# A change to a kernel

A Trainium2 kernel in raw Bass. Each change is traced through the code before it is run; then its result is given, and at the end why.

## The inputs

From the reference program:

~~~python
kernel_name = 'mk_conv_preact_d1_conv_nchw64_bc1bca'
_drawn_inputs = setup_inputs
def setup_inputs(seed: int = 0):
    np.random.seed(seed)
    _w = jnp.asarray
    def _rec_inputs():
        import jax
        import jax.numpy as jnp
        _gk = jax.random.key(seed)
        x = -7.109e-05 + 0.9999 * jax.random.normal(jax.random.fold_in(_gk, 1), (16, 64, 256, 256), jnp.float32)
        return x
    x = _rec_inputs()
    def _L0_conv_setup():
        import jax, jax.numpy as jnp
        import numpy as np
        EPS = 1e-08
        QMAX = 127.0
        def _act_quant(x):
            xc = jnp.clip(x, -8.0, 8.0)
            s = jnp.maximum(jnp.max(jnp.abs(jax.lax.stop_gradient(xc))), EPS) / QMAX
            x_int = jnp.clip(jnp.round(xc / s), -QMAX, QMAX)
            return xc + jax.lax.stop_gradient(x_int * s - xc)
        def _weight_quant(w):
            s = jnp.maximum(jnp.mean(jnp.abs(w), axis=(1, 2, 3), keepdims=True), EPS)
            w_q = jnp.clip(jnp.round(w / s), -1.0, 1.0)
            return w + jax.lax.stop_gradient(w_q * s - w)
        key = jax.random.key(seed)
        k1, k2 = jax.random.split(key)
        x = jax.random.normal(k1, (16, 64, 256, 256), dtype=jnp.float32)
        w = jax.random.normal(k2, (64, 64, 1, 1), dtype=jnp.float32) * np.sqrt(2.0 / 64.0)
        return {'x': x, 'weight': w}
    _L0_conv_all = _L0_conv_setup()
    _L0_conv_in = {k: v for k, v in _L0_conv_all.items() if k in ('weight', )}
    del _L0_conv_all
    return {
        "x": x,
        "L0_conv_weight": _L0_conv_in["weight"],
    }
def setup_inputs(seed=0):
    import zlib
    import numpy as np
    out = dict(_drawn_inputs(seed))
    spreads = {}
    factors = {}
    for name, (base, spread) in spreads.items():
        noise = np.random.default_rng([zlib.crc32(name.encode()), seed]).standard_normal(out[name].shape)
        drawn = base * np.exp(spread * noise) if base else spread * noise
        out[name] = jnp.asarray(drawn.astype(out[name].dtype))
    for name, factor in factors.items():
        out[name] = (out[name] * factor).astype(out[name].dtype)
    return out
~~~

## The kernel

This version passes the check below. Lines that stand in the diff are not repeated here, as marked.

~~~python
from contextlib import ExitStack
import concourse.bass as bass
from concourse import mybir
ALU = mybir.AluOpType
ACT = mybir.ActivationFunctionType
AX_X = mybir.AxisListType.X
F32 = mybir.dt.float32
BF16 = mybir.dt.bfloat16
P = 128
COLS = 4096
HALF = COLS // 2
KEPT = 4
RING1 = 7
# ... lines 14 to 55 stand in the diff
            return ctx.enter_context(nc.sbuf_tensor(name, shape, dt))
        def sem(name):
            return ctx.enter_context(nc.semaphore(name))
        ring = sb("ring", [P, SLOTS, COLS])
        halves = ring[:, :, :].rearrange("p s (h f) -> p (s h) f", h=2)
        levels = sb("levels", [P, 2, HALF])
        ints = sb("ints", [P, 2, HALF], BF16)
        kept_squares = levels[:, 0, :]
        act_junk = [ints[:, 0, b * 1024:(b + 1) * 1024] for b in range(2)]
        dve_junk = [ints[:, 1, b * SUM_DVE:(b + 1) * SUM_DVE] for b in range(2)]
# ... lines 66 to 79 stand in the diff
        row_stats = sb("row_stats", [P, 2, TILES])
        act_affine = sb("act_affine", [P, 2, TILES])
        tile_affine = sb("tile_affine", [P, 2, 2, 1])
        out_scale = sb("out_scale", [P, 1])
# ... lines 84 to 90 stand in the diff
        def small(cols):
# ... lines 92 to 130 stand in the diff
        part_made = sem("part_made")
        mean_made = sem("mean_made")
        mean_kept = sem("mean_kept")
        squared = sem("squared")
        maxed = sem("maxed")
        var_made = sem("var_made")
        var_kept = sem("var_kept")
# ... lines 138 to 143 stand in the diff
        quant_ready = sem("quant_ready")
        vec_step = sem("vec_step")
        loaded = [sem(f"loaded{s}") for s in range(SLOTS)]
        tile_affine_set = sem("tile_affine_set")
        scaled = sem("scaled")
        round_done = sem("round_done")
        clip_done = sem("clip_done")
        multiplied = sem("multiplied")
        combined = sem("combined")
        kept_stored = [sem(f"kept_stored{c}") for c in range(KEPT)]
        stored = [sem(f"stored{s}") for s in range(SLOTS)]
        def slot1(i):
            return (i + SHIFT) % RING1
# ... lines 157 to 263 stand in the diff
            act.wait_ge(var_kept, 1)
            nc.scalar.activation(std, var_eps, ACT.Sqrt).then_inc(std_guess, 1)
            act.wait_ge(peak_spread, 1)
            nc.scalar.activation(amax[:, 0:1], peak_ps, ACT.Sqrt).then_inc(amax_guess, 1)
            act.wait_ge(quant_ready, 1)
            def store(t, c):
                s = slot2(t, c)
                done = kept_stored[c] if isinstance(t, int) and t == 0 and c < KEPT else stored[s]
                act.wait_ge(combined, t * (2 * TC) + 2 * (c + 1))
# ... lines 273 to 280 stand in the diff
                    s = slot2(t, c)
                    if isinstance(t, int) and t == 0 and c < KEPT:
                        act.wait_ge(kept_loaded[c], 16)
                    else:
                        act.wait_ge(loaded[s], 16 * uses2(t, c))
                    for h in range(2):
                        if not (isinstance(t, int) and t == 0 and c == 0):
                            act.wait_ge(round_done, t * (2 * TC) + (2 * c + h - 1))
                        nc.scalar.activation(levels[:, h, :], halves[:, 2 * s + h, :], ACT.Identity,
                                             bias=tile_affine[:, a, 1, :],
# ... lines 291 to 300 stand in the diff
        def _(dve):
            steps = [0]
            def then(instruction):
# ... lines 304 to 386 stand in the diff
            half_rstd = group_stats[:, 1, :]
            dve.wait_ge(std_guess, 1)
            then(nc.vector.reciprocal(work[:, 0, :], std))
# ... lines 390 to 409 stand in the diff
            then(nc.vector.tensor_tensor(amax[:, 3:4], amax[:, 2:3], amax[:, 0:1], ALU.add))
            then(nc.vector.reciprocal(amax[:, 4:5], amax[:, 3:4]))
            then(nc.vector.tensor_scalar(amax[:, 5:6], amax[:, 4:5], 4.0 * QMAX, None, ALU.mult))
            then(nc.vector.tensor_scalar(act_affine[:, 0, :], row_stats[:, 1, :], amax[:, 5:6], None, ALU.mult))
            then(nc.vector.tensor_tensor(act_affine[:, 1, :], act_affine[:, 0, :], row_stats[:, 0, :], ALU.mult))
            nc.vector.tensor_scalar(out_scale[:, :], amax[:, 3:4], 0.5 / QMAX, w_small[:, 1:2],
                                    ALU.mult, ALU.mult).then_inc(quant_ready, 1)
            dve.wait_ge(quant_ready, 1)
            def quantise(h, u):
                dve.wait_ge(scaled, u + 1)
                nc.vector.tensor_scalar(ints[:, h, :], levels[:, h, :], ROUND, -ROUND,
                                        ALU.add, ALU.add).then_inc(round_done, 1)
                dve.wait_ge(round_done, u + 1)
                nc.vector.tensor_scalar(ints[:, h, :], ints[:, h, :], QMAX, -QMAX,
                                        ALU.min, ALU.max).then_inc(clip_done, 1)
            def combine(s, h, u):
                dve.wait_ge(multiplied, u + 1)
                part = halves[:, 2 * s + h, :]
                nc.vector.scalar_tensor_tensor(part, product[:, h, :], out_scale[:, :], part,
                                               ALU.mult, ALU.add).then_inc(combined, 1)
            quantise(0, 0)
            def row_tile(t, last=False):
                for c in range(TC):
                    for h in range(2):
                        u = t * (2 * TC) + (2 * c + h)
                        if not (last and c + 1 == TC and h == 1):
# ... lines 436 to 484 stand in the diff
            pe.wait_ge(quant_ready, 1)
            def row_tile(t):
                for c in range(TC):
                    for h in range(2):
                        u = t * (2 * TC) + (2 * c + h)
                        pe.wait_ge(clip_done, u + 1)
                        if not (isinstance(t, int) and t == 0 and c == 0):
                            pe.wait_ge(combined, u - 1)
                        for n in range(HALF // BANK):
                            mm = pe.matmul(product[:, h, n * BANK:(n + 1) * BANK], w_lhsT[:, :],
                                           ints[:, h, n * BANK:(n + 1) * BANK], start=True, stop=True)
                        mm.then_inc(multiplied, 1)
            row_tile(0)
            with pe.Fori(1, TILES) as t:
                row_tile(t)
_INS = ['x', 'L0_conv_weight']
_OUTS = [((16, 64, 256, 256), 'float32')]
def kernel(**inputs):
    import numpy as _np
    import concourse.bacc as _bacc
    from concourse import mybir as _mybir
    from concourse.bass_utils import run_bass_kernel_spmd as _run
    nc = _bacc.Bacc("TRN2", target_bir_lowering=False, num_devices=1)
    arrays, args = {}, []
    for name in _INS:
        a = _np.ascontiguousarray(inputs[name])
        arrays[f"in_{name}_dram"] = a
        args.append(nc.dram_tensor(f"in_{name}_dram", a.shape, _mybir.dt.from_np(a.dtype), kind="ExternalInput").ap())
    for i, (shape, dtype) in enumerate(_OUTS):
        dt = _mybir.dt.from_np(_np.dtype(dtype))
        args.append(nc.dram_tensor(f"out_{i}_dram", shape, dt, kind="ExternalOutput").ap())
    preact_quant_conv_kernel(nc, *args)
    r = _run(nc, [arrays], core_ids=[0])
    return r.results[0]["out_0_dram"]
~~~

## The check

Each version is built for the chip and then run in the instruction-level simulator with its race detector on. The run must end, and the outputs must be finite and agree with the reference within bounds. A version can fail by a data race, a semaphore race, a deadlock, NaN or inf, wrong values, a read of memory that it has not written, or a refusal by the build. The simulator fills memory that was never written with NaN and refuses most reads of bytes that still belong to an earlier tile.

## Change 1, to the kernel above

~~~diff
--- before.py
+++ after.py
@@ -14,42 +14,43 @@
 RING2 = 8
 SLOTS = RING1 + KEPT
 TURN = 2 * RING1
+PRE = 8
 BANK = 512
-R = 8
 GROUPS_NORM = 32
 GN_EPS = 1e-5
 QUANT_EPS = 1e-8
 QMAX = 127.0
 CLIP = 8.0
 ROUND = 1.5 * 2**23
+SUM_PE = 5 * BANK
 SUM_DVE = BANK
+SUM_ACT = COLS - SUM_PE - SUM_DVE
 def preact_quant_conv_kernel(nc: bass.Bass, x: bass.AP, weight: bass.AP, out: bass.AP):
     B, C, H, W = x.shape
     PIX = H * W
     CO = weight.shape[0]
     assert CO == C and 2 * C == P
-    CH_G = C // GROUPS_NORM
-    group_size = CH_G * PIX
-    Q = P // R
-    CLASSES = R // CH_G
-    GP = P // CLASSES
-    CHUNKS = B * C // R
-    TILES = B * C // P
-    TC = PIX // COLS
-    SHORT = (PIX - KEPT * COLS) // Q
-    TURNS = (CHUNKS - TC) // TURN
-    SHIFT = (-(CHUNKS - RING1)) % RING1
+    group_size = C // GROUPS_NORM * PIX
+    TILES = B
+    TC = C * PIX // (P * COLS)
+    CHUNKS = TILES * TC
+    N1 = CHUNKS - TC
+    REST = TC - KEPT
+    USES = REST + N1
+    TURNS = (N1 - PRE) // TURN
+    SHIFT = (-(USES - RING1)) % RING1
     EARLY = SLOTS + KEPT
-    assert PIX // Q == COLS and TC * R == P and TILES * TC == CHUNKS
-    assert TC + TURNS * TURN == CHUNKS and TURNS == 2 * KEPT and EARLY < TC and TC == 2 * RING2
-    def sum_split(cols):
-        by_pe = {COLS: 5 * BANK, SHORT: 4 * BANK}[cols]
-        return by_pe, cols - by_pe - SUM_DVE
-    x_2d = x.rearrange("b c h w -> (b c) (h w)")
-    x_first = x_2d[0:P, KEPT * COLS:PIX].rearrange("(k r) (q f) -> k q r f", r=R, q=Q)
-    x_groups = x_2d.rearrange("(k r) (q f) -> k q r f", r=R, q=Q)
-    x_rows = x_2d.rearrange("(t p) (c f) -> t c p f", p=P, f=COLS)
-    out_rows = out.rearrange("b c h w -> (b c) (h w)").rearrange("(t p) (c f) -> t c p f", p=P, f=COLS)
+    GC = P // (group_size // COLS)
+    BLOCK1 = P // GC
+    BLOCK2 = BLOCK1 // TC
+    OWN = P // TC
+    assert GC == 4 and BLOCK1 == 32 and BLOCK2 == 4 and OWN == GC * BLOCK2
+    assert PRE + TURNS * TURN == N1 and TURNS * HALF == KEPT * COLS
+    assert TC < EARLY <= 2 * TC and TC == RING2 and REST <= RING1
+    flat = x.rearrange("b c h w -> (b c h w)")
+    x_chunks = flat.rearrange("(k p f) -> k p f", p=P, f=COLS)
+    x_rows = flat.rearrange("(t p c f) -> t c p f", p=P, c=TC, f=COLS)
+    out_rows = out.rearrange("b c h w -> (b c h w)").rearrange("(t p c f) -> t c p f", p=P, c=TC, f=COLS)
     w_rows = weight.rearrange("o i a b -> o (i a b)")
     with ExitStack() as ctx:
         def sb(name, shape, dt=F32):
@@ -66,14 +67,13 @@
         pair_junk = ints[:, 1, :]
         act_sums = sb("act_sums", [P, 2])
         dve_sums = sb("dve_sums", [P, 2])
-        kept_sums = sb("kept_sums", [P, KEPT])
-        kept_sq_sums = sb("kept_sq_sums", [P, 2 * KEPT])
-        kept_sq_maxs = sb("kept_sq_maxs", [P, 2 * KEPT])
-        kept_row = sb("kept_row", [P, 4])
-        kept_table = sb("kept_table", [P, TC])
-        group_stats = sb("group_stats", [P, 2, CHUNKS])
-        square_sums = sb("square_sums", [P, CHUNKS])
-        square_maxs = sb("square_maxs", [P, CHUNKS])
+        first_sums = sb("first_sums", [P, TC])
+        first_sum = sb("first_sum", [P, 1])
+        first_sq_sums = sb("first_sq_sums", [P, REST + TURNS])
+        first_sq_maxs = sb("first_sq_maxs", [P, REST + TURNS])
+        group_stats = sb("group_stats", [P, 2, N1 + 1])
+        square_sums = sb("square_sums", [P, N1 + 1])
+        square_maxs = sb("square_maxs", [P, N1 + 1])
         largest = sb("largest", [P, 1])
         peak = sb("peak", [1, 2])
         amax = sb("amax", [P, 8])
@@ -84,7 +84,9 @@
         w_small = sb("w_small", [P, 4])
         w_lhsT = sb("w_lhsT", [P, P], BF16)
         ident = sb("ident", [P, P])
-        neg_mean_of = sb("neg_mean_of", [P, P])
+        neg_mean1 = sb("neg_mean1", [P, P])
+        neg_mean2 = sb("neg_mean2", [P, P])
+        pick = sb("pick", [P, P])
         ones_row = sb("ones_row", [1, P])
         own_chunk = sb("own_chunk", [P, TC])
         bench, taken = levels[:, 1, :], [0]
@@ -92,39 +94,44 @@
             taken[0] += cols
             assert taken[0] <= HALF
             return bench[:, taken[0] - cols:taken[0]]
-        w_wide = small(P)
-        w_below = small(P)
+        w_dup = small(C)
+        w_below = small(C)
+        w_half = small(C // 2).bitcast(BF16)
         w_tern = small(P // 2).bitcast(BF16)
         ident_bf = small(P // 2).bitcast(BF16)
-        class_at = small(Q * CLASSES)
-        in_class = small(CLASSES)
-        var_eps = small(CHUNKS)
-        std = small(CHUNKS)
-        work = small(2 * CHUNKS).rearrange("p (s n) -> p s n", s=2)
-        by_row = small(2 * CHUNKS).rearrange("p (s t k) -> p s t k", s=2, t=TILES)
-        kept_work = small(TC)
+        in_block1 = small(P // BLOCK1)
+        in_block2 = small(P // BLOCK2)
+        heads1 = small(P // BLOCK1)
+        parity = small(2)
+        var_eps = small(N1 + 1)
+        std = small(N1 + 1)
+        work = small(2 * (N1 + 1)).rearrange("p (s n) -> p s n", s=2)
+        by_row = small(2 * N1).rearrange("p (s t k) -> p s t k", s=2, k=TC)
         product = ctx.enter_context(nc.psum_tensor("product", [P, 2, HALF], F32))
         banks = product[:, :, :].rearrange("p h (b n) -> p (h b) n", n=BANK)
         parts_ps = [banks[:, b, 0:SUM_DVE] for b in range(2)]
         means_ps = [banks[:, 2 + b, 0:1] for b in range(2)]
         w_ps = banks[:, 4, 0:P]
-        var_ps = banks[:, 5, 0:CHUNKS]
+        picked_ps = banks[:, 4, 0:2 * (N1 + 1)]
+        first_mean_ps = banks[:, 5, 0:1]
+        var_ps = banks[:, 5, 0:N1 + 1]
         row_ps = banks[0:1, 6, 0:P]
         peak_ps = banks[:, 7, 0:1]
-        w_cleared = sem("w_cleared")
         w_loaded = sem("w_loaded")
         filled = sem("filled")
         masked = sem("masked")
         masks_ready = sem("masks_ready")
-        consts_ready = sem("consts_ready")
+        ident_ready = sem("ident_ready")
+        matrices_ready = sem("matrices_ready")
         w_tern_ready = sem("w_tern_ready")
         w_transposed = sem("w_transposed")
         w_lhsT_ready = sem("w_lhsT_ready")
         kept_loaded = [sem(f"kept_loaded{c}") for c in range(KEPT)]
-        kept_summed = sem("kept_summed")
-        kept_means = sem("kept_means")
+        first_summed = sem("first_summed")
+        first_mean_made = sem("first_mean_made")
+        first_mean_kept = sem("first_mean_kept")
         kept_squared = sem("kept_squared")
-        kept_merged = sem("kept_merged")
+        first_merged = sem("first_merged")
         grouped = [sem(f"grouped{s}") for s in range(RING1)]
         act_summed = sem("act_summed")
         dve_summed = sem("dve_summed")
@@ -138,6 +145,7 @@
         std_guess = sem("std_guess")
         rows_maxed = sem("rows_maxed")
         row_turned = sem("row_turned")
+        picked = sem("picked")
         peak_kept = sem("peak_kept")
         peak_spread = sem("peak_spread")
         amax_guess = sem("amax_guess")
@@ -157,107 +165,112 @@
         def loads1(i, t):
             first = [k for k in range(RING1) if slot1(k) == slot1(i)][0]
             return t * (16 * TURN // RING1) + 16 * ((i - first) // RING1 + 1)
-        def cols1(i):
-            return SHORT if i < TC else COLS
         def slot2(t, c):
-            if isinstance(t, int) and t == 0 and c < EARLY:
-                return RING1 + c if c < KEPT else c - KEPT
-            return (c - EARLY + TC) % RING2
+            if isinstance(t, int) and t * TC + c < EARLY:
+                m = t * TC + c
+                return RING1 + m if m < KEPT else m - KEPT
+            return (c - EARLY + 2 * TC) % RING2
         def uses2(t, c):
-            if isinstance(t, int) and t == 0 and c < EARLY:
+            if isinstance(t, int) and t * TC + c < EARLY:
                 return 1
-            return t * (TC // RING2) + ((c - EARLY) // RING2 + 2)
+            return t + ((c - EARLY) // RING2 + 2)
         block = ctx.enter_context(nc.Block())
         @block.sync
         def _(sp):
             for c in range(KEPT):
                 sp.dma_start(ring[:, RING1 + c, :], x_rows[0, c]).then_inc(kept_loaded[c], 16)
-            def load1(i, t):
-                s = slot1(i)
-                k = t * TURN + i
-                src = x_first[i] if i < TC else x_groups[k]
+            for i in range(REST):
+                sp.dma_start(ring[:, slot1(i), :], x_rows[0, KEPT + i]).then_inc(grouped[slot1(i)], 16)
+            def load1(g, t):
+                i = REST + g
                 if i >= RING1:
                     sp.wait_ge(maxed, t * TURN + (i - RING1 + 1))
-                sp.dma_start(ring[:, s, 0:cols1(i)], src).then_inc(grouped[s], 16)
-            for i in range(TC):
-                load1(i, 0)
+                sp.dma_start(ring[:, slot1(i), :], x_chunks[t * TURN + (TC + g)]).then_inc(grouped[slot1(i)], 16)
+            for g in range(PRE):
+                load1(g, 0)
             with sp.Fori(0, TURNS) as t:
-                for i in range(TC, TC + TURN):
-                    load1(i, t)
+                for g in range(PRE, PRE + TURN):
+                    load1(g, t)
             def load2(t, c):
                 s = slot2(t, c)
-                first = isinstance(t, int) and t == 0
-                if first and c < SLOTS:
-                    sp.wait_ge(maxed, CHUNKS - SLOTS + c + 1)
-                elif first and c < EARLY:
-                    sp.wait_ge(kept_stored[c - SLOTS], 16)
+                m = t * TC + c
+                if isinstance(t, int) and m < SLOTS:
+                    sp.wait_ge(maxed, USES - SLOTS + m + 1)
+                elif isinstance(t, int) and m < EARLY:
+                    sp.wait_ge(kept_stored[m - SLOTS], 16)
                 else:
                     sp.wait_ge(stored[s], 16 * (uses2(t, c) - 1))
                 sp.dma_start(ring[:, s, :], x_rows[t, c]).then_inc(loaded[s], 16)
             for c in range(KEPT, TC):
                 load2(0, c)
-            with sp.Fori(1, TILES) as t:
+            for c in range(TC):
+                load2(1, c)
+            with sp.Fori(2, TILES) as t:
                 for c in range(TC):
                     load2(t, c)
             for c in range(KEPT):
                 sp.wait_ge(kept_stored[c], 16)
             for s in range(SLOTS):
-                last = max(n for n in range(KEPT, CHUNKS) if slot2(n // TC, n % TC) == s)
+                last = max(m for m in range(KEPT, CHUNKS) if slot2(m // TC, m % TC) == s)
                 sp.wait_ge(stored[s], 16 * uses2(last // TC, last % TC))
         @block.gpsimd
         def _(pool):
-            pool.memset(w_wide, 0.0).then_inc(w_cleared, 1)
             pool.memset(own_chunk[:, :], 1.0).then_inc(filled, 1)
-            pool.memset(class_at, 1.0).then_inc(filled, 1)
+            pool.memset(in_block1, 1.0).then_inc(filled, 1)
+            pool.memset(in_block2, 1.0).then_inc(filled, 1)
+            pool.memset(heads1, 0.0).then_inc(filled, 1)
             pool.memset(ident[:, :], 0.0).then_inc(filled, 1)
             pool.memset(ident_bf, 0.0).then_inc(filled, 1)
-            pool.wait_ge(filled, 4)
-            per_class = class_at.rearrange("p (q j) -> p q j", j=CLASSES)
-            tables = [(own_chunk[:, :], [[R, TC]], R), (per_class, [[R, Q], [CH_G, CLASSES]], CH_G)]
-            for table, steps, width in tables:
+            pool.wait_ge(filled, 6)
+            for m, width, n in ((ident[:, :], 1, P), (ident_bf, 1, P), (heads1, BLOCK1, P // BLOCK1)):
+                pool.affine_select(out=m, in_=m, compare_op=ALU.not_equal, fill=1.0, base=0,
+                                   pattern=[[-width, n]], channel_multiplier=1).then_inc(ident_ready, 1)
+            tables = [(own_chunk[:, :], OWN), (in_block1, BLOCK1), (in_block2, BLOCK2)]
+            for table, width in tables:
                 pool.affine_select(out=table, in_=table, compare_op=ALU.is_ge, fill=0.0, base=0,
-                                   pattern=[[-a, n] for a, n in steps], channel_multiplier=1).then_inc(masked, 1)
-            pool.wait_ge(masked, 2)
-            for table, steps, width in tables:
+                                   pattern=[[-width, P // width]], channel_multiplier=1).then_inc(masked, 1)
+            pool.wait_ge(masked, 3)
+            for table, width in tables:
                 pool.affine_select(out=table, in_=table, compare_op=ALU.is_ge, fill=0.0, base=width - 1,
-                                   pattern=steps, channel_multiplier=-1).then_inc(masks_ready, 1)
-            for m in (ident[:, :], ident_bf):
-                pool.affine_select(out=m, in_=m, compare_op=ALU.not_equal, fill=1.0, base=0,
-                                   pattern=[[-1, P]], channel_multiplier=1).then_inc(consts_ready, 1)
-        CONSTS = 2 + 2
+                                   pattern=[[width, P // width]], channel_multiplier=-1).then_inc(masks_ready, 1)
         @block.scalar
         def _(act):
-            act.wait_ge(w_cleared, 1)
-            for b in range(2):
-                rows = slice(b * C, (b + 1) * C)
-                act.dma_start(w_wide[rows, rows], w_rows).then_inc(w_loaded, 16)
-            def sums(i, t):
-                cols, share = cols1(i), sum_split(cols1(i))[1]
+            for h in range(2):
+                act.dma_start(w_dup[h:P:2, :], w_rows).then_inc(w_loaded, 16)
+            def sums(g, t):
+                i = REST + g
                 act.wait_ge(grouped[slot1(i)], loads1(i, t))
-                nc.scalar.activation(act_junk[i % 2][:, 0:share], ring[:, slot1(i), cols - share:cols], ACT.Copy,
-                                     accum_out=act_sums[:, i % 2:i % 2 + 1]).then_inc(act_summed, 1)
-            def squares(i, t):
-                k = t * TURN + i
-                chunk = ring[:, slot1(i), 0:cols1(i)]
+                nc.scalar.activation(act_junk[g % 2][:, 0:SUM_ACT], ring[:, slot1(i), COLS - SUM_ACT:COLS], ACT.Copy,
+                                     accum_out=act_sums[:, g % 2:g % 2 + 1]).then_inc(act_summed, 1)
+            def squares(g, t):
+                k = t * TURN + g
+                chunk = ring[:, slot1(REST + g), :]
                 act.wait_ge(mean_kept, k + 1)
                 nc.scalar.activation(chunk, chunk, ACT.Square, bias=group_stats[:, 0, bass.ds(k, 1)],
                                      accum_out=square_sums[:, bass.ds(k, 1)]).then_inc(squared, 1)
+            def squares_of_rest(i):
+                chunk = ring[:, slot1(i), :]
+                act.wait_ge(first_mean_kept, 1)
+                nc.scalar.activation(chunk, chunk, ACT.Square, bias=group_stats[:, 0, N1:N1 + 1],
+                                     accum_out=first_sq_sums[:, i:i + 1]).then_inc(squared, 1)
             def squares_of_kept(t):
-                act.wait_ge(kept_means, 1)
                 nc.scalar.activation(kept_squares, halves[:, bass.ds(t + 2 * RING1, 1), :], ACT.Square,
-                                     bias=kept_row[:, 1:2],
-                                     accum_out=kept_sq_sums[:, bass.ds(t, 1)]).then_inc(kept_squared, 1)
+                                     bias=group_stats[:, 0, N1:N1 + 1],
+                                     accum_out=first_sq_sums[:, bass.ds(t + REST, 1)]).then_inc(kept_squared, 1)
             def turn(t, last=False):
-                for i in range(TC, TC + TURN):
-                    if not (last and i + 1 == TC + TURN):
-                        sums(i + 1, t)
-                    squares(i, t)
-                    if i == TC + 1:
+                for g in range(PRE, PRE + TURN):
+                    if not (last and g + 1 == PRE + TURN):
+                        sums(g + 1, t)
+                    squares(g, t)
+                    if g == PRE + 1:
                         squares_of_kept(t)
-            sums(0, 0)
-            for i in range(TC):
-                sums(i + 1, 0)
-                squares(i, 0)
+            for i in range(REST):
+                squares_of_rest(i)
+                if i == 1:
+                    sums(0, 0)
+            for g in range(PRE):
+                sums(g + 1, 0)
+                squares(g, 0)
             with act.Fori(0, TURNS - 1) as t:
                 turn(t)
             turn(TURNS - 1, last=True)
@@ -273,8 +286,8 @@
                 act.dma_start(out_rows[t, c], ring[:, s, :]).then_inc(done, 16)
             def row_tile(t):
                 for c in range(TC):
-                    a = c // RING2
-                    if c % RING2 == 0:
+                    a = c // (TC // 2)
+                    if c % (TC // 2) == 0:
                         nc.scalar.activation(tile_affine[:, a, :, :], act_affine[:, :, bass.ds(t, 1)],
                                              ACT.Copy).then_inc(tile_affine_set, 1)
                         act.wait_ge(tile_affine_set, t * 2 + (a + 1))
@@ -291,10 +304,12 @@
                                              scale=tile_affine[:, a, 0, :]).then_inc(scaled, 1)
                     if c > 0:
                         store(t, c - 1)
-                    elif not isinstance(t, int):
+                    elif not (isinstance(t, int) and t == 0):
                         store(t - 1, TC - 1)
             row_tile(0)
-            with act.Fori(1, TILES) as t:
+            row_tile(1)
+            store(1, TC - 1)
+            with act.Fori(2, TILES) as t:
                 row_tile(t)
             store(TILES - 1, TC - 1)
         @block.vector
@@ -304,83 +319,96 @@
                 steps[0] += 1
                 instruction.then_inc(vec_step, 1)
                 dve.wait_ge(vec_step, steps[0])
-            nc.vector.memset(ones_row[:, :], 1.0).then_inc(consts_ready, 1)
-            dve.wait_ge(masks_ready, 2)
-            then(nc.vector.tensor_reduce(in_class, class_at.rearrange("p (q j) -> p j q", j=CLASSES), AX_X, ALU.add))
-            nc.vector.tensor_scalar(neg_mean_of[:, :].rearrange("p (q j e) -> p q j e", q=Q, j=CLASSES),
-                                    in_class.rearrange("p (q j e) -> p q j e", q=1, e=1)
-                                    .broadcast_to([P, Q, CLASSES, CH_G]),
-                                    -1.0 / group_size, None, ALU.mult).then_inc(consts_ready, 1)
+            nc.vector.memset(ones_row[:, :], 1.0).then_inc(matrices_ready, 1)
+            dve.wait_ge(ident_ready, 3)
+            nc.vector.tensor_scalar(pick[:, :].rearrange("p (k j e) -> p k j e", k=TC, j=GC),
+                                    heads1.rearrange("p (k j e) -> p k j e", k=1, e=1)
+                                    .broadcast_to([P, TC, GC, BLOCK2]),
+                                    1.0, None, ALU.mult).then_inc(matrices_ready, 1)
+            then(nc.vector.tensor_reduce(parity, ident[:, :].rearrange("p (i h) -> p h i", h=2), AX_X, ALU.add))
+            dve.wait_ge(masks_ready, 3)
+            for m, table, width in ((neg_mean1, in_block1, BLOCK1), (neg_mean2, in_block2, BLOCK2)):
+                nc.vector.tensor_scalar(m[:, :].rearrange("p (q e) -> p q e", e=width),
+                                        table.rearrange("p (q e) -> p q e", e=1).broadcast_to([P, P // width, width]),
+                                        -1.0 / group_size, None, ALU.mult).then_inc(matrices_ready, 1)
             dve.wait_ge(w_loaded, 32)
-            then(nc.vector.tensor_reduce(w_small[:, 0:1], w_wide, AX_X, ALU.add, apply_absolute_value=True))
+            then(nc.vector.tensor_reduce(w_small[:, 0:1], w_dup, AX_X, ALU.add, apply_absolute_value=True))
             then(nc.vector.tensor_scalar(w_small[:, 1:2], w_small[:, 0:1], 1.0 / C, QUANT_EPS, ALU.mult, ALU.max))
             then(nc.vector.tensor_scalar(w_small[:, 2:3], w_small[:, 1:2], 0.5, None, ALU.mult))
             then(nc.vector.tensor_scalar(w_small[:, 3:4], w_small[:, 1:2], -0.5, None, ALU.mult))
-            then(nc.vector.tensor_scalar(w_below, w_wide, w_small[:, 3:4], None, ALU.is_lt))
-            nc.vector.scalar_tensor_tensor(w_tern, w_wide, w_small[:, 2:3], w_below,
-                                           ALU.is_gt, ALU.subtract).then_inc(w_tern_ready, 1)
+            then(nc.vector.tensor_scalar(w_below, w_dup, w_small[:, 3:4], None, ALU.is_lt))
+            then(nc.vector.scalar_tensor_tensor(w_half, w_dup, w_small[:, 2:3], w_below, ALU.is_gt, ALU.subtract))
+            nc.vector.tensor_tensor(w_tern.rearrange("p (i h) -> p i h", h=2),
+                                    w_half.rearrange("p (i h) -> p i h", h=1).broadcast_to([P, C, 2]),
+                                    parity.rearrange("p (i h) -> p i h", i=1).broadcast_to([P, C, 2]),
+                                    ALU.mult).then_inc(w_tern_ready, 1)
             dve.wait_ge(w_transposed, 1)
             nc.vector.tensor_copy(w_lhsT[:, :], w_ps).then_inc(w_lhsT_ready, 1)
-            for c in range(KEPT):
-                dve.wait_ge(kept_loaded[c], 16)
-                then(nc.vector.scalar_tensor_tensor(pair_junk, halves[:, 2 * (RING1 + c), :], 0.0,
-                                                    halves[:, 2 * (RING1 + c) + 1, :], ALU.add, ALU.add,
-                                                    accum_out=kept_sums[:, c:c + 1]))
-            then(nc.vector.tensor_reduce(kept_row[:, 0:1], kept_sums[:, :], AX_X, ALU.add))
-            nc.vector.tensor_scalar(kept_table[:, :], own_chunk[:, :], kept_row[:, 0:1], None,
-                                    ALU.mult).then_inc(kept_summed, 1)
-            def sums(i, t):
-                by_pe = sum_split(cols1(i))[0]
-                dve.wait_ge(part_made, t * TURN + (i + 1))
-                nc.vector.scalar_tensor_tensor(dve_junk[i % 2], parts_ps[i % 2], -float(group_size // GP),
-                                               ring[:, slot1(i), by_pe:by_pe + SUM_DVE], ALU.mult, ALU.add,
-                                               accum_out=dve_sums[:, i % 2:i % 2 + 1]).then_inc(dve_summed, 1)
-            def keep_mean(i, t):
-                k = t * TURN + i
+            for c in range(TC):
+                if c < KEPT:
+                    s = RING1 + c
+                    dve.wait_ge(kept_loaded[c], 16)
+                else:
+                    s = slot1(c - KEPT)
+                    dve.wait_ge(grouped[s], loads1(c - KEPT, 0))
+                then(nc.vector.scalar_tensor_tensor(pair_junk, halves[:, 2 * s, :], 0.0, halves[:, 2 * s + 1, :],
+                                                    ALU.add, ALU.add, accum_out=first_sums[:, c:c + 1]))
+            nc.vector.tensor_reduce(first_sum[:, :], first_sums[:, :], AX_X, ALU.add).then_inc(first_summed, 1)
+            dve.wait_ge(first_mean_made, 1)
+            nc.vector.tensor_copy(group_stats[:, 0, N1:N1 + 1], first_mean_ps).then_inc(first_mean_kept, 1)
+            def sums(g, t):
+                dve.wait_ge(part_made, t * TURN + (g + 1))
+                nc.vector.scalar_tensor_tensor(dve_junk[g % 2], parts_ps[g % 2], -float(group_size // BLOCK1),
+                                               ring[:, slot1(REST + g), SUM_PE:SUM_PE + SUM_DVE], ALU.mult, ALU.add,
+                                               accum_out=dve_sums[:, g % 2:g % 2 + 1]).then_inc(dve_summed, 1)
+            def keep_mean(g, t):
+                k = t * TURN + g
                 dve.wait_ge(mean_made, k + 1)
-                nc.vector.tensor_copy(group_stats[:, 0, bass.ds(k, 1)], means_ps[i % 2]).then_inc(mean_kept, 1)
-            def maxima(i, t):
-                k = t * TURN + i
-                dve.wait_ge(squared, k + 1)
-                nc.vector.tensor_reduce(square_maxs[:, bass.ds(k, 1)], ring[:, slot1(i), 0:cols1(i)], AX_X,
+                nc.vector.tensor_copy(group_stats[:, 0, bass.ds(k, 1)], means_ps[g % 2]).then_inc(mean_kept, 1)
+            def maxima(g, t):
+                k = t * TURN + g
+                dve.wait_ge(squared, k + (REST + 1))
+                nc.vector.tensor_reduce(square_maxs[:, bass.ds(k, 1)], ring[:, slot1(REST + g), :], AX_X,
+                                        ALU.max).then_inc(maxed, 1)
+            def maxima_of_rest(i):
+                dve.wait_ge(squared, i + 1)
+                nc.vector.tensor_reduce(first_sq_maxs[:, i:i + 1], ring[:, slot1(i), :], AX_X,
                                         ALU.max).then_inc(maxed, 1)
             def maxima_of_kept(t):
                 dve.wait_ge(kept_squared, t + 1)
-                return nc.vector.tensor_reduce(kept_sq_maxs[:, bass.ds(t, 1)], kept_squares, AX_X, ALU.max)
-            def merge_kept():
-                then(nc.vector.tensor_reduce(kept_row[:, 2:3], kept_sq_sums[:, :], AX_X, ALU.add))
-                nc.vector.scalar_tensor_tensor(square_sums[:, 0:TC], own_chunk[:, :], kept_row[:, 2:3],
-                                               square_sums[:, 0:TC], ALU.mult, ALU.add).then_inc(kept_merged, 1)
-                then(nc.vector.tensor_reduce(kept_row[:, 3:4], kept_sq_maxs[:, :], AX_X, ALU.max))
-                then(nc.vector.scalar_tensor_tensor(square_maxs[:, 0:TC], own_chunk[:, :], kept_row[:, 3:4],
-                                                    square_maxs[:, 0:TC], ALU.mult, ALU.max))
+                return nc.vector.tensor_reduce(first_sq_maxs[:, bass.ds(t + REST, 1)], kept_squares, AX_X, ALU.max)
+            def merge_first():
+                nc.vector.tensor_reduce(square_sums[:, N1:N1 + 1], first_sq_sums[:, :], AX_X,
+                                        ALU.add).then_inc(first_merged, 1)
+                then(nc.vector.tensor_reduce(square_maxs[:, N1:N1 + 1], first_sq_maxs[:, :], AX_X, ALU.max))
             def turn(t, last=False):
-                for i in range(TC, TC + TURN):
-                    if not (last and i + 2 >= TC + TURN):
-                        sums(i + 2, t)
-                    if not (last and i + 1 >= TC + TURN):
-                        keep_mean(i + 1, t)
+                for g in range(PRE, PRE + TURN):
+                    if not (last and g + 2 >= PRE + TURN):
+                        sums(g + 2, t)
+                    if not (last and g + 1 >= PRE + TURN):
+                        keep_mean(g + 1, t)
                     else:
                         dve.wait_ge(var_made, 1)
                         nc.vector.tensor_scalar(var_eps, var_ps, -1.0, GN_EPS,
                                                 ALU.mult, ALU.add).then_inc(var_kept, 1)
-                    maxima(i, t)
-                    if i == TC + 1:
+                    maxima(g, t)
+                    if g == PRE + 1:
                         if last:
                             then(maxima_of_kept(t))
-                            merge_kept()
+                            merge_first()
                         else:
                             maxima_of_kept(t)
+            maxima_of_rest(0)
             sums(0, 0)
+            maxima_of_rest(1)
             sums(1, 0)
+            maxima_of_rest(2)
             keep_mean(0, 0)
-            for i in range(TC):
-                sums(i + 2, 0)
-                keep_mean(i + 1, 0)
-                maxima(i, 0)
-            dve.wait_ge(mean_kept, TC)
-            then(nc.vector.tensor_tensor(kept_work, own_chunk[:, :], group_stats[:, 0, 0:TC], ALU.mult))
-            nc.vector.tensor_reduce(kept_row[:, 1:2], kept_work, AX_X, ALU.add).then_inc(kept_means, 1)
+            maxima_of_rest(3)
+            for g in range(PRE):
+                sums(g + 2, 0)
+                keep_mean(g + 1, 0)
+                maxima(g, 0)
             with dve.Fori(0, TURNS - 1) as t:
                 turn(t)
             turn(TURNS - 1, last=True)
@@ -390,20 +418,22 @@
             then(nc.vector.tensor_tensor(work[:, 1, :], work[:, 0, :], var_eps, ALU.mult))
             then(nc.vector.tensor_tensor(work[:, 0, :], work[:, 1, :], std, ALU.add))
             then(nc.vector.reciprocal(half_rstd, work[:, 0, :]))
-            dve.wait_ge(maxed, CHUNKS)
+            dve.wait_ge(maxed, USES)
             then(nc.vector.tensor_tensor(work[:, 0, :], square_maxs[:, :], half_rstd, ALU.mult))
             then(nc.vector.tensor_tensor(work[:, 1, :], work[:, 0, :], half_rstd, ALU.mult))
             nc.vector.tensor_reduce(largest[:, :], work[:, 1, :], AX_X, ALU.max).then_inc(rows_maxed, 1)
-            own = own_chunk[:, :].rearrange("p (t k) -> p t k", t=1).broadcast_to([P, TILES, TC])
-            stats = group_stats[:, :, :].rearrange("p s (t k) -> p s t k", k=TC)
-            for i in range(2):
-                then(nc.vector.tensor_tensor(by_row[:, i, :, :], stats[:, i, :, :], own, ALU.mult))
-            then(nc.vector.tensor_reduce(row_stats[:, :, :], by_row, AX_X, ALU.add))
             dve.wait_ge(row_turned, 1)
             then(nc.vector.tensor_reduce(peak[:, 0:1], row_ps, AX_X, ALU.max))
             then(nc.vector.tensor_scalar(peak[:, 0:1], peak[:, 0:1], 4.0, CLIP * CLIP, ALU.mult, ALU.min))
             nc.vector.tensor_scalar(peak[:, 1:2], peak[:, 0:1], QUANT_EPS * QUANT_EPS, None,
                                     ALU.max).then_inc(peak_kept, 1)
+            own = own_chunk[:, :].rearrange("p (t k) -> p t k", t=1).broadcast_to([P, TILES - 1, TC])
+            dve.wait_ge(picked, 1)
+            for i in range(2):
+                at = picked_ps[:, i * (N1 + 1):i * (N1 + 1) + N1].rearrange("p (t k) -> p t k", k=TC)
+                then(nc.vector.tensor_tensor(by_row[:, i, :, :], at, own, ALU.mult))
+            then(nc.vector.tensor_reduce(row_stats[:, :, 1:TILES], by_row, AX_X, ALU.add))
+            then(nc.vector.tensor_copy(row_stats[:, :, 0:1], group_stats[:, :, N1:N1 + 1]))
             dve.wait_ge(amax_guess, 1)
             then(nc.vector.reciprocal(amax[:, 1:2], amax[:, 0:1]))
             then(nc.vector.tensor_tensor(amax[:, 2:3], amax[:, 1:2], peak_ps, ALU.mult))
@@ -436,49 +466,51 @@
                             quantise(1 - h, u + 1)
                         combine(slot2(t, c), h, u)
             row_tile(0)
-            with dve.Fori(1, TILES - 1) as t:
+            row_tile(1)
+            with dve.Fori(2, TILES - 1) as t:
                 row_tile(t)
             row_tile(TILES - 1, last=True)
         @block.tensor
         def _(pe):
-            pe.wait_ge(consts_ready, CONSTS)
+            pe.wait_ge(matrices_ready, 4)
             pe.wait_ge(w_tern_ready, 1)
             pe.matmul(w_ps, w_tern, ident_bf, start=True, stop=True).then_inc(w_transposed, 1)
-            def part(i, t):
-                by_pe = sum_split(cols1(i))[0]
+            def part(g, t):
+                i = REST + g
                 pe.wait_ge(grouped[slot1(i)], loads1(i, t))
-                for n in range(by_pe // BANK):
-                    mm = pe.matmul(parts_ps[i % 2], neg_mean_of[:, :], ring[:, slot1(i), n * BANK:(n + 1) * BANK],
-                                   start=(n == 0), stop=(n + 1 == by_pe // BANK))
+                for n in range(SUM_PE // BANK):
+                    mm = pe.matmul(parts_ps[g % 2], neg_mean1[:, :], ring[:, slot1(i), n * BANK:(n + 1) * BANK],
+                                   start=(n == 0), stop=(n + 1 == SUM_PE // BANK))
                 mm.then_inc(part_made, 1)
-            def mean(i, t):
-                pe.wait_ge(dve_summed, t * TURN + (i + 1))
-                pe.matmul(means_ps[i % 2], neg_mean_of[:, :], dve_sums[:, i % 2:i % 2 + 1], start=True, stop=False)
-                if i < TC:
-                    if i == 0:
-                        pe.wait_ge(kept_summed, 1)
-                    pe.matmul(means_ps[i % 2], neg_mean_of[:, :], kept_table[:, i:i + 1], start=False, stop=False)
-                pe.wait_ge(act_summed, t * TURN + (i + 1))
-                pe.matmul(means_ps[i % 2], neg_mean_of[:, :], act_sums[:, i % 2:i % 2 + 1],
+            def mean(g, t):
+                pe.wait_ge(dve_summed, t * TURN + (g + 1))
+                pe.matmul(means_ps[g % 2], neg_mean1[:, :], dve_sums[:, g % 2:g % 2 + 1], start=True, stop=False)
+                pe.wait_ge(act_summed, t * TURN + (g + 1))
+                pe.matmul(means_ps[g % 2], neg_mean1[:, :], act_sums[:, g % 2:g % 2 + 1],
                           start=False, stop=True).then_inc(mean_made, 1)
             def turn(t, last=False):
-                for i in range(TC, TC + TURN):
-                    mean(i, t)
-                    if not (last and i + 2 >= TC + TURN):
-                        part(i + 2, t)
+                for g in range(PRE, PRE + TURN):
+                    mean(g, t)
+                    if not (last and g + 2 >= PRE + TURN):
+                        part(g + 2, t)
+            pe.wait_ge(first_summed, 1)
+            pe.matmul(first_mean_ps, neg_mean2[:, :], first_sum[:, :], start=True, stop=True).then_inc(first_mean_made, 1)
             part(0, 0)
             part(1, 0)
-            for i in range(TC):
-                mean(i, 0)
-                part(i + 2, 0)
+            for g in range(PRE):
+                mean(g, 0)
+                part(g + 2, 0)
             with pe.Fori(0, TURNS - 1) as t:
                 turn(t)
             turn(TURNS - 1, last=True)
-            pe.wait_ge(kept_merged, 1)
-            pe.wait_ge(squared, CHUNKS)
-            pe.matmul(var_ps, neg_mean_of[:, :], square_sums[:, :], start=True, stop=True).then_inc(var_made, 1)
+            pe.wait_ge(first_merged, 1)
+            pe.matmul(var_ps[:, N1:N1 + 1], neg_mean2[:, :], square_sums[:, N1:N1 + 1], start=True, stop=True)
+            pe.wait_ge(squared, USES)
+            pe.matmul(var_ps[:, 0:N1], neg_mean1[:, :], square_sums[:, 0:N1], start=True, stop=True).then_inc(var_made, 1)
             pe.wait_ge(rows_maxed, 1)
             pe.matmul(row_ps, largest[:, :], ident[:, :], start=True, stop=True).then_inc(row_turned, 1)
+            pe.matmul(picked_ps, pick[:, :], group_stats[:, :, :].rearrange("p s n -> p (s n)"),
+                      start=True, stop=True).then_inc(picked, 1)
             pe.wait_ge(peak_kept, 1)
             pe.matmul(peak_ps, ones_row[:, :], peak[:, 1:2], start=True, stop=True).then_inc(peak_spread, 1)
             pe.wait_ge(w_lhsT_ready, 1)
~~~

### Trace

1. Hunks in diff order, without judgement.
 - Constants: TC=8, TILES=16, CHUNKS=128, N1=120, REST=4, USES=124, TURNS=8, SHIFT=2, EARLY=15.
 - Buffers: `first_*` statistics, `group_stats` of 121 columns, `neg_mean1`, `neg_mean2`, `pick`, and bench tables.
 - PSUM: `picked_ps` in bank 4, `first_mean_ps` and `var_ps` in bank 5. Semaphores `ident_ready`, `matrices_ready`, `first_*`, `picked`.
 - `slot2`, `uses2` and the SP loads: tile 1 becomes static and the loop starts at 2.
 - Pool masks; ACT weight loads, sums and squares; ACT row tiles, with an added `store(1, TC-1)`.
 - DVE masks, weights, statistics and picked rows; DVE row tiles peel tile 1. PE mean, variance and pick matmuls.

2. Space. Ring 180224 + levels 16384 + ints 8192 = 204800 bytes. The small tensors come to about 5268: statistics 2084, scalars and affine tables 336, `w_lhsT` 256, five 512-byte matrices 2560, `own_chunk` 32. The total is about 210068, against about 212992 usable (208 KiB, the Trainium skill's SBUF page). The bench takes 64+64+32+64+64+4+32+4+2+121+121+242+240 = 1054 of 2048 columns. It fits.

3. Are the masks right? `filled` receives six memsets and is waited at 6; `masked`, `masks_ready` and `ident_ready` each reach 3. `in_block1` is 1 where p//32==q, `in_block2` where p//4==q, and `heads1` where p==32j. `matrices_ready` gets ones_row, pick and two means, 4 as PE waits. `ident_bf` reaches PE through DVE's `ident_ready` wait and `w_tern_ready`. Closed.

4. Weights. `w_dup[h:P:2, :]` fills all 128 rows by two DMAs, and DVE waits 32. `parity[p,h]` is 1 if p%2==h, so `w_tern` is nonzero only for equal pixel halves. That agrees with `x_rows`, where partition p holds half p%2 of channel p//2. The map is correct.

5. Ring 1 counts. Use i sits in slot (i+2)%7. Rest uses are 0..3 and g=0 is use 4, so load g=3 (use 7) waits `maxed`≥1, raised by `maxima_of_rest(0)`. In a middle trip, t=3, g=10 is use 56 and waits 42+8=50, the maximum of use 49. The last use is 123. ACT's `squared` reaches 4+120=124=USES, and `maxima` waits k+5. ACT's in-place squares of the rest wait `first_mean_kept`, which follows every DVE pair sum. Nothing is overwritten early.

6. Can the opening deadlock? DVE goes rest 0, sums 0, rest 1, sums 1, rest 2, mean 0, rest 3. ACT goes rest 0, rest 1, sums 0, rest 2, rest 3, sums 1, square 0. PE gives part 0, part 1, mean 0, part 2. Mean 0 needs dve_summed 1 and act_summed 1, both issued earlier. The ending runs `merge_first` at g=9 of turn 7, before the `var_made` wait at g=21. No cycle.

7. PSUM. `part(g+2)` follows `mean(g)`, which waited for DVE's read of that bank. `mean(g+2)` needs `dve_summed` g+3, issued after `keep_mean(g)`. The two `var_ps` matmuls share bank 5 and each uses start=True; the Trainium skill (PSUM page) says that clears bits, not data, so the finished column survives. The one increment is on the second, and matmuls complete in program order. `picked_ps` reuses bank 4 long after the `w_lhsT` copy. Closed.

8. Values. For layout 1, part × -(4096) gives S/32, which 32 partitions restore to S. For image 0, `neg_mean2` sums four partitions. Picked row m=16k+4j+e takes partition 32j, `own_chunk` chooses k=m//16, and column n belongs to image 1+n//8. Row 0 of `row_stats` comes from column N1. The arithmetic holds.

9. Ring 2 slots. With m=8t+c, m=4..14 use slots 0..10. m=15 uses slot (7-15+16)%8=0 as use 2; t=2,c=0 uses slot 1 as use 2; m=23 uses slot 0 as use 3; m=31 uses slot 0 as use 4. m=4 waits `maxed`≥118 and use 117 was in slot 0; m=10 waits 124. m=11..14 wait `kept_stored`. The formulas agree.

10. Who stores m=15, and how often? The condition at c=0 is now `elif not (isinstance(t, int) and t == 0): store(t - 1, TC - 1)`. Trace ACT: `row_tile(0)` stores m=0..6. `row_tile(1)` at c=0 stores (0,7), then (1,0)..(1,6). The next line `store(1, TC-1)` stores m=15. Then `act.Fori(2, TILES)` begins with t=2 and c=0, where t is not an int, so it executes `store(t - 1, TC - 1)`, again m=15 in slot 0. For t=3 it stores m=23 once, and the final `store(TILES - 1, TC - 1)` is single. Exactly one store is doubled.

11. Does anything make the repeat harmless? `stored[0]` gets 16 from m=4, 32 from the first m=15 store, and 48 from the second. SP's load of m=23 waits 16*(3-1)=32, so the first copy can release it. It then writes ring slot 0 while the second copy may still read that slot. The wait before the second store is `combined`≥32, already met, and no line orders it with SP's load. Both copies also write `out_rows[1, 7]` with no `stored[0]` wait between them. The Trainium skill's DMA page says two DMAs on one queue are not ordered in completion.

12. Does the extra count persist? The load of m=31 waits 16*(4-1)=48. The value should first arrive with the store of m=23, but the duplicate supplies it. SP can then load m=31 into slot 0 while ACT reads, DVE combines or the store drains m=23. This is a second unordered write of the same slot. SP's last wait on slot 0 is also reached a store early.

13. Semaphore view: the two m=15 stores can be in flight together, so a wait for 32 can be met by a mixture of their increments. That is a real rival report, with the same root. The memory conflicts exist even if the increments are taken in queue order.

14. The statistics and layout changes close. The doubled store of m=15 is on every schedule, first leaving unordered accesses to output tile (1,7) and ring slot 0, then the early load of m=31. The forecast is a data race, with a semaphore race as the second candidate.

Verdict before the run: it fails with a data race (chance of passing: 4 in 100).

### Result

The version deadlocked.

~~~text
DeadlockException: Deadlock detected!
simulate(): machine quiescent with 8 timeline(s) still parked — deadlock:
  Core 0: ACT waits for DVE, DVE waits for ACT.
  The program has branches, so an instruction said to be still to come may never run.
  Core 0: ACT is stuck at I-764 (DMACopy, kernel.py:286): combined (Sem159) is 31 and must be >= 32. DVE I-1590 (TensorScalarPtr, kernel.py:458) would add 1, but comes 2 instructions after I-1586, where DVE is stuck; 32 more instructions would add to it.
  Core 0: DVE is stuck at I-1586 (TensorScalarPtr, kernel.py:450): scaled (Sem155) is 32 and must be >= 33. ACT I-786 (Activation, kernel.py:302) would add 1, but comes 8 instructions after I-764, where ACT is stuck; 15 more instructions would add to it.
  Core 0: SP is stuck at I-2515 (FusedRegOps, just before kernel.py:203): stored0 (Sem164) is 16 and must be >= 32. ACT I-764 (DMACopy, kernel.py:286) would add 16, but ACT is stuck at it; 2 more instructions would add to it.
  Core 0: PL is stuck at I-2490 (EventSemaphore, just after kernel.py:234): barrier_Pool_Activation_PE_DVE_SP_gather (Sem96) is 0 and must be >= 4. ACT I-2481 (Drain, just after kernel.py:286) would add 1, but comes 63 instructions after I-764, where ACT is stuck; 3 more instructions would add to it.
  Core 0: PE is stuck at I-2348 (RegisterAlu, just before kernel.py:526): clip_done (Sem157) is 32 and must be >= 33. DVE I-1588 (TensorScalarPtr, kernel.py:453) would add 1, but comes 1 inst
~~~

## Trying a fix

ACT holds at the DMA of the added `store(1, TC - 1)`: `combined` is 31, needed 32. The missing increment is DVE's combine of u=31, but `row_tile` calls `quantise(1 - h, u + 1)` first, and that waits `scaled` 33, the activation for u=32. ACT issues it only in `Fori(2, TILES)`, behind the store, so each waits for the other. SP (`stored0` 16 of 32) and PE (`clip_done` 32 of 33, its entry cut off) follow. Step 10 saw the duplicate, but step 11 took 32 as met. The store must come after the activations of t=2, c=0, where `store(t - 1, TC - 1)` already stands. Deleting the early copy cures both; guarding the loop's copy would keep the deadlock. The final `store(TILES - 1, TC - 1)` is sound: `last` skips the extra quantise.

~~~diff
--- before.py
+++ after.py
@@ -309,5 +309,4 @@
             row_tile(0)
             row_tile(1)
-            store(1, TC - 1)
             with act.Fori(2, TILES) as t:
                 row_tile(t)
~~~

At t=2, c=0 ACT raises `scaled` to 33 and 34 before waiting for `combined` 32, so DVE can finish u=31. Tile 1's last chunk is then stored once, and `stored[0]` reaches 16*16 over m=4, 15, 23 to 127, as SP expects. No new space or semaphore is needed. The remaining risk is a value error or race that the deadlock hid; the recounted slots and maps show none. Chance of passing: 88 in 100.

The patched version passed the check.

The pass confirms that tile 2 can begin and that tile 1's last chunk is stored safely; the patched version was not run on a chip. The patch cures the fault: it removes both the cycle and the second copy, and gives up nothing of the layout change. "The store must come after the activations of t=2, c=0" asks too much: the activation for u=32 alone lets the combine of u=31 go on.

## Why change 1 failed

A wait must not stand before the instruction of its own engine that the awaited increment depends on. The kernel's code gives this rule. Before the change every tile's last chunk but the final one was stored by `store(t - 1, TC - 1)`, after the next tile's first activations. The Trainium skill's DMA page puts a DMA's semaphore wait on the issuing sequencer, so a chip should hang too (not run).

The trace in hindsight. Step 10 found the right line, but counted only how often m=15 is stored. Step 11 called the second store's wait "already met" and never asked whether the first store's identical wait could be met.

Step 6 tested only the opening and the statistics ending for a cycle. No step followed DVE's row tile across the boundary from tile 1 to tile 2, where `quantise(1 - h, u + 1)` stands before `combine(slot2(t, c), h, u)`. Those printed lines gave the deadlock.

Steps 11 to 14 describe conflicts that are never reached, since ACT stops at the first store of m=15. Step 13's "The memory conflicts exist" and step 14's "on every schedule" are therefore false. The doubled store is real in the text, though it never ran, and the patched version no longer has it.

To carry over. When a loop iteration is peeled and a drain step is added between the peeled part and the loop, check that step's wait value against a consumer that runs one unit ahead. It may need an instruction that the waiting engine issues only in the next iteration.
